# A change to a kernel

A Trainium2 kernel in raw Bass. Each change is traced through the code before it is run; then its result is given, and at the end why.

## The inputs

From the reference program:

~~~python
kernel_name = 'mk_macaron_d2_jaxref_r8_84f7f8'
~~~

The reference program's inputs, by name, type and shape:

~~~text
L0_attn_x: float32 [2, 1024, 128]
L0_attn_Wq: float32 [128, 128]
L0_attn_Wk: float32 [128, 128]
L0_attn_Wv: float32 [128, 128]
L0_attn_Wo: float32 [128, 128]
L0_attn_Wg: float32 [16, 128]
L0_attn_bg: float32 [16]
L0_ffn_Wr: float32 [128, 8]
L0_ffn_br: float32 [8]
L0_ffn_W1: float32 [8, 128, 128]
L0_ffn_b1: float32 [8, 128]
L0_ffn_W2: float32 [8, 128, 128]
L0_ffn_b2: float32 [8, 128]
L1_attn_Wq: float32 [128, 128]
L1_attn_bq: float32 [128]
L1_attn_Wk: float32 [128, 128]
L1_attn_bk: float32 [128]
L1_attn_Wv: float32 [128, 128]
L1_attn_bv: float32 [128]
L1_attn_gamma: float32 [128]
L1_attn_beta: float32 [128]
L1_ffn_Wr: float32 [128, 8]
L1_ffn_W1: float32 [8, 128, 512]
L1_ffn_b1: float32 [8, 512]
L1_ffn_W2: float32 [8, 512, 128]
L1_ffn_b2: float32 [8, 128]
~~~

## The kernel

This version passes the check below. Parts that the changes do not touch are left out, as marked.

~~~python
from contextlib import ExitStack
import concourse.bass as bass
from concourse import mybir
ALU = mybir.AluOpType
ACT = mybir.ActivationFunctionType
AX = mybir.AxisListType
F32 = mybir.dt.float32
BF16 = mybir.dt.bfloat16
U32 = mybir.dt.uint32
I32 = mybir.dt.int32
P = 128
B, S = 2, 1024
N = B * S
T = N // P
TB = S // P
E = 8
CAP = N // E
F1 = 512
FB = F1 // P
NT = T + E - 1
H, DH = 16, 8
EPS = 1e-5
QSCALE = DH ** -0.5
BIG = 65536.0
WB = F1 + FB * P + FB
SL = 8
NG = H // 4
GR = B * NG
PAIRS = 9
KQ = PAIRS * DH
MR = KQ
Q3R = 3
HQ = TB // 2
NPT = 12
SI = 1
MI = 3
LEAD = 0
VD = 1
VG = 2
NBB = 3
STEPS = [(0, j) for j in range(TB)] + [(1, j) for j in range(TB)]
NS = len(STEPS)
Z0 = 3
ZSTEPS = [GR // 2 * NS + Z0 + n for n in range(16)]
COLS = {}
def _columns():
    at = 0
    for name, width in (
        ("ident", P), ("tri", P), ("r8", P), ("r16", P), ("e256", P), ("jt", P), ("ti", NT * E), ("ids", T + 1),
        ("f0_wr", E), ("f0_br", E), ("f0_b1", E), ("f1_wr", E), ("a0_bg", 1), ("a1_bq", 1), ("a1_bk", 1),
        ("f0_w1", E * P), ("f0_w2", E * P), ("f0_b2", E * P),
        ("a0_wq", P), ("a0_wk", P), ("a0_wg", P), ("a0_wv", DH * P), ("a0_wo", P), ("hsum", 2 * 32),
        ("a1_wq", P), ("a1_wk", P), ("a1_wv", P), ("a1_bv", P), ("a1_gamma", P), ("a1_beta", P),
    ):
        COLS[name] = (at, width)
        at += width
    return at
NCOL = _columns()
EARLY = COLS["f0_w1"][0]
FFN0 = COLS["a0_wq"][0]
def head_of(group, g):
    u, ab = (group % NG) // 2, group % 2
    return 8 * u + 2 * g + ab
def units_of(group):
    return [(4 * group + g, h) for h in range(2) for g in range(4)]
def tiles_of_unit(h):
    return range(HQ * h, HQ * (h + 1))
def attention_turns():
    turns, last = [], None
    for hh, h in [x for G in range(GR) for x in units_of(G)]:
        for n, i in enumerate(tiles_of_unit(h)):
            turns.append(("A", hh, i))
            if n == SI and last:
                turns.append(("S", *last))
            if n == MI and last:
                turns.append(("M", *last))
        last = (hh, h)
    return turns + [("S", *last), ("M", *last)]
# ... lines 79 to 107 left out
def macaron_kernel(nc, x_in, params, f1_pack, f1_b2, out):
    with ExitStack() as ctx:
        def sb(name, shape, dt=F32):
            return ctx.enter_context(nc.sbuf_tensor(name, shape, dt))
        def sem(name):
            return ctx.enter_context(nc.semaphore(name))
        X = sb("X", [P, T, P])
        XN = sb("XN", [P, T, P + 1])
        XNT = sb("XNT", [P, N])
        C = sb("C", [P, NCOL])
        TRI = sb("TRI", [P, P], BF16)
        ONES = sb("ONES", [P, P], BF16)
        IDB = sb("IDB", [P, P], BF16)
        STATS = sb("STATS", [P, T, 6])
        MV = sb("MV", [P, T, 2])
        RSTD = sb("RSTD", [P, T])
        EPS1 = sb("EPS1", [P, 1])
        FILL = sb("FILL", [P, P + 1])
        MT = sb("MT", [P, 4, P], BF16)
        B2 = sb("B2", [P, E * P])
        LG = sb("LG", [P, T, E])
        LMAX = sb("LMAX", [P, T])
        EX = sb("EX", [P, T, E])
        SUM = sb("SUM", [P, T])
        GATE = sb("GATE", [P, T])
        HIT = sb("HIT", [P, T * E])
        NTH = sb("NTH", [P, T * E])
        MASK = sb("MASK", [P, E, T])
        MASKB = sb("MASKB", [P, E * T], BF16)
        INCL = sb("INCL", [P, E * T])
        POS = sb("POS", [P, E * T])
        PRD = sb("PRD", [P, E, T])
        SLOT = sb("SLOT", [P, T])
        PLACE = sb("PLACE", [P, T])
        KEPT = sb("KEPT", [P, T])
        SCAT = sb("SCAT", [P, T])
        GATH = sb("GATH", [P, T])
        EFF = sb("EFF", [P, T])
        CMP = sb("CMP", [P, E, T])
        TILES = sb("TILES", [P, E])
        ENDS = sb("ENDS", [P, E])
        BASE = sb("BASE", [P, E])
        CMP2 = sb("CMP2", [P, NT, E])
        OWNER = sb("OWNER", [P, NT])
        OWNERI = sb("OWNERI", [P, NT], I32)
        SCATI = sb("SCATI", [P, T], U32)
        GATHI = sb("GATHI", [P, T], U32)
        ARENA = sb("ARENA", [P, 32768])
        class Carve:
            def __init__(self):
                self.at = 0
            def __call__(self, *shape):
                size = 1
                for s in shape:
                    size *= s
                a = ARENA[:, self.at:self.at + size]
                self.at += size
                assert self.at <= 32768
                return a
            def bf(self, size):
                a = ARENA[:, self.at:self.at + size // 2].bitcast(BF16)
                self.at += size // 2
                assert self.at <= 32768
                return a
        WEIGHTS = 32768 - E * WB
        WT = ARENA[:, WEIGHTS:WEIGHTS + E * WB]
        m = Carve()
        XG = m(T * P).rearrange("p (t d) -> p t d", t=T)
        YG = m(T * P).rearrange("p (t d) -> p t d", t=T)
        XS = m(NT * (P + 1)).rearrange("p (t d) -> p t d", t=NT)
        XST = m(NT * P)
        EO = m(NT * P).rearrange("p (t d) -> p t d", t=NT)
        HB = m(2 * F1).rearrange("p (r f) -> p r f", r=2)
        HG = m(2 * F1).rearrange("p (r f) -> p r f", r=2)
# ... lines 182 to 184 left out
        KT = m(N)
        QT = m(N)
        GT = m(N)
        RL = m(2 * 512).rearrange("p (r n) -> p r n", r=2)
        EXQ = m(2 * 512).rearrange("p (r n) -> p r n", r=2)
        KV = m(2 * S).rearrange("p (r n) -> p r n", r=2)
        ST = m(2 * S).rearrange("p (r n) -> p r n", r=2)
        QS = m(8 * S).rearrange("p (r n) -> p r n", r=8)
        Y = m(2 * S).rearrange("p (b n) -> p b n", b=2)
        m = Carve()
        Q3 = m.bf(Q3R * 4 * S).rearrange("p (r g n) -> p r g n", r=Q3R, g=4)
        K3 = m.bf(Q3R * 4 * S).rearrange("p (r g n) -> p r g n", r=Q3R, g=4)
        SPLIT = m.at
        PT = m(NPT * 512).rearrange("p (r n) -> p r n", r=NPT)
        MD = m(NPT * P).rearrange("p (r n) -> p r n", r=NPT)
        ZT = m(2 * S).rearrange("p (r n) -> p r n", r=2)
        m.at = max(m.at, SPLIT + 2 * 1024 + 2 * 3 * N // 2)
        V9 = m(T * H * 9).rearrange("p (t h j) -> p t h j", t=T, h=H)
        BQS = m(1)
        ONE8 = m(32)
        NM = m(4 * TB).rearrange("p (r i) -> p r i", r=4)
        NMR = m(4 * TB).rearrange("p (r i) -> p r i", r=4)
        M3 = m.bf(4 * 3 * TB).rearrange("p (r c) -> p r c", r=4)
        RD = m(32).rearrange("p (c g) -> p c g", g=4)
        assert m.at <= WEIGHTS
        sp0 = ARENA[:, SPLIT:SPLIT + 2 * 1024 + 2 * 3 * N // 2]
        QF = sp0[:, 0:1024].rearrange("p (r n) -> p r n", r=2)
        RF = sp0[:, 1024:2048].rearrange("p (r n) -> p r n", r=2)
        PART = sp0[:, 2048:].bitcast(BF16).rearrange("p (w a n) -> p w a n", w=2, a=3)
        Z = XNT[:, :].rearrange("p (t d) -> p t d", t=T)
        PS = ctx.enter_context(nc.psum_tensor("PS", [P, 8, 512], F32))
        sx = [nc.dram_tensor("slots_x", [T * P, P], F32, kind="Internal").ap()] * 2
        sx += [nc.dram_tensor(f"slots_x{k}", [NT * P, P + 1], F32, kind="Internal").ap() for k in (2, 3)]
        sy = nc.dram_tensor("slots_y", [T * P, P], F32, kind="Internal").ap()
        ty = nc.dram_tensor("tokens_y", [N, P], F32, kind="Internal").ap()
        qd = nc.dram_tensor("q_parts", [H, 3, DH, N], BF16, kind="Internal").ap()
        kd = nc.dram_tensor("k_parts", [H, 3, DH, N], BF16, kind="Internal").ap()
        def col(name, k=None, n=None):
            at, width = COLS[name]
            if k is None:
                return C[:, at:at + width]
            return C[:, at + k:at + k + n]
        x_loaded = [sem(f"x_loaded{c}") for c in range(4)]
        early_loaded = sem("early_loaded")
        ffn0_loaded = sem("ffn0_loaded")
        rest_loaded = sem("rest_loaded")
        consts_made = sem("consts_made")
        fill_made = sem("fill_made")
        eps_made = sem("eps_made")
        ids_made = sem("ids_made")
        slots_filled = [sem(f"slots_filled{k}") for k in range(4)]
        y_loaded = [sem(f"y_loaded{c}") for c in range(4)]
        y_scattered = sem("y_scattered")
        dve_step = sem("dve_step")
        pool_step = sem("pool_step")
        act_step = sem("act_step")
        var_ready = sem("var_ready")
        std_ready = sem("std_ready")
        xn_ready = sem("xn_ready")
        xt_turned = sem("xt_turned")
        xt_copied = sem("xt_copied")
        logits_done = sem("logits_done")
        lg_ready = sem("lg_ready")
        ex_ready = sem("ex_ready")
        mask_ready = sem("mask_ready")
        counts_done = sem("counts_done")
        index_ready = sem("index_ready")
        gath_ready = sem("gath_ready")
        owner_ready = sem("owner_ready")
        xg_ready = sem("xg_ready")
        scattered = sem("scattered")
        xs_loaded = [sem(f"xs_loaded{k}") for k in range(6)]
        xs_turned = sem("xs_turned")
        xs_copied = sem("xs_copied")
        hid_done = sem("hid_done")
        hid_biased = sem("hid_biased")
        hid_active = sem("hid_active")
        eo_done = sem("eo_done")
        eo_copied = sem("eo_copied")
        eo_stored = sem("eo_stored")
        w_loaded = sem("w_loaded")
        w1_copied = sem("w1_copied")
        gathered = [sem(f"gathered{k}") for k in range(T)]
        x_updated = sem("x_updated")
        g_done = sem("g_done")
        g_ready = sem("g_ready")
        qk_done = sem("qk_done")
        exq_done = sem("exq_done")
        qk_ready = sem("qk_ready")
        v_done = sem("v_done")
        kv_done = sem("kv_done")
        state_done = sem("state_done")
        qs_done = sem("qs_done")
        sums_done = sem("sums_done")
        y_copied = sem("y_copied")
        lin_done = sem("lin_done")
        proj_done = sem("proj_done")
        qf_done = sem("qf_done")
        part0_done = sem("part0_done")
        parts_done = sem("parts_done")
        parts_stored = [sem(f"parts_stored{b}") for b in range(B)]
        vproj_done = sem("vproj_done")
        v9_ones = sem("v9_ones")
        v9_ready = sem("v9_ready")
        ones_loaded = sem("ones_loaded")
        one8_made = sem("one8_made")
        ring_loaded = [sem(f"ring_loaded{k}") for k in range(Q3R)]
        a_scores = sem("a_scores")
        a_max = sem("a_max")
        m_split = sem("m_split")
        m_turned = sem("m_turned")
        m_copied = sem("m_copied")
        m_rows = [sem(f"m_rows{k}") for k in range(4)]
        b_scores = sem("b_scores")
        b_exp = sem("b_exp")
        b_masked = sem("b_masked")
        pv_done = sem("pv_done")
        z_copied = sem("z_copied")
        z_turned = sem("z_turned")
        z_scaled = sem("z_scaled")
        out_stored = sem("out_stored")
        x_rows = x_in.rearrange("(t p) d -> p t d", p=P)
        out_rows = out.rearrange("(t p) d -> p t d", p=P)
        sx_rows = [a.rearrange("(t p) d -> p t d", p=P) for a in sx]
        ty_rows = ty.rearrange("(t p) d -> p t d", p=P)
        sy_rows = sy.rearrange("(t p) d -> p t d", p=P)
        STAGES = (("ffn0", 0, 0), ("lin", 1, None), ("ffn0", 2, 1), ("ffn1", 3, 2), ("soft", 4, None), ("ffn1", 5, 3))
        def tiles_of(kind):
            return T if kind == "ffn0" else NT
        def chunks_of(kind):
            n = tiles_of(kind)
            return [(a, min(a + 4, n)) for a in range(0, n, 4)]
        def before(k, per0, per1):
            return min(k, 2) * per0 + max(k - 2, 0) * per1
        plan = attention_plan()
        turns = [x for x in plan if x[0] in "AT"]
        ring = [x for x in plan if x[0] in "BM"]
        ring_number = {x: n for n, x in enumerate(ring)}
        scores = [x for x in turns if x[0] == "A"]
        score_number = {x: n for n, x in enumerate(scores)}
        maxima = [x[1:] for x in plan if x[0] == "M"]
        maxima_number = {x: n for n, x in enumerate(maxima)}
        last_scores = {}
        for hh, h in maxima:
            last_scores[hh, h] = score_number["A", hh, tiles_of_unit(h)[-1]]
        def last_unit(hh):
            return max(n for n, x in enumerate(maxima) if x[0] == hh)
        def rows_stored(hh, h):
            return 16 * sum(x[0] % 4 == hh % 4 for x in maxima[:maxima_number[hh, h] + 1])
        turn_number = {x: n for n, x in enumerate(turns)}
        def columns(m):
            half, j = STEPS[m % NS]
            if half == 0:
                return 4 * P, (P * j if j < HQ else None)
            return 4 * P, (P * (j - HQ) if j >= HQ else None)
        def unit_columns(h):
            return 3 * HQ * h, 3 * HQ
        def masked_before(m):
            return 4 * (2 * HQ * (m // NS) + sum(columns(k)[1] is not None for k in range(m % NS)))
        def head_number(hh):
            G, g = divmod(hh, 4)
            return G // NG, head_of(G, g)
        block = ctx.enter_context(nc.Block())
        @block.sync
        def _(sp):
            for a in range(0, T, 4):
                sp.dma_start(X[:, a:a + 4, :], x_rows[:, a:a + 4, :]).then_inc(x_loaded[a // 4], 16)
            sp.wait_ge(x_loaded[3], 16)
            sp.dma_start(C[:, EARLY:FFN0], params[:, EARLY:FFN0]).then_inc(ffn0_loaded, 16)
            sp.wait_ge(fill_made, 2)
            for k, n, width in ((0, T, P), (2, NT, P + 1), (3, NT, P + 1)):
                sp.dma_start(sx_rows[k], FILL[:, 0:width].unsqueeze(1).to_broadcast([P, n, width])
                             ).then_inc(slots_filled[k], 16)
            sp.dma_start(C[:, FFN0:NCOL], params[:, FFN0:NCOL]).then_inc(rest_loaded, 16)
            for e in range(E):
                sp.dma_start(WT[:, e * WB:(e + 1) * WB], f1_pack[e]).then_inc(w_loaded, 16)
            sp.dma_start(B2[:, :], f1_b2[:, :]).then_inc(w_loaded, 16)
            def moe(kind, k):
                sp.wait_ge(scattered, 16 * T * (k + 1))
                for c, (a, b) in enumerate(chunks_of(kind)):
                    width = P if kind == "ffn0" else P + 1
                    sp.dma_start(XS[:, a:b, 0:width], sx_rows[k][:, a:b, :]).then_inc(xs_loaded[c], 16)
                if kind == "ffn0":
                    for e in range(E):
                        sp.wait_ge(eo_copied, before(k, E, NT) + e + 1)
                        sp.dma_start(sy_rows[:, 2 * e:2 * e + 2, :], EO[:, 2 * e:2 * e + 2, :]).then_inc(eo_stored, 16)
                    return
                sp.wait_ge(y_scattered, 16 * NT * (k - 1))
                for c in range(T // 4):
                    sp.dma_start(YG[:, 4 * c:4 * c + 4, :], ty_rows[:, 4 * c:4 * c + 4, :]).then_inc(y_loaded[c], 16)
            def soft():
                def store_parts(b, w):
                    sp.wait_ge(parts_done, 2 * (2 * b + w + 1))
                    half = slice(b * S, (b + 1) * S)
                    for a in range(3):
                        sp.dma_start((qd, kd)[w][:, a, :, half], PART[:, w, a, half]).then_inc(parts_stored[b], 16)
                def load_group(G):
                    sp.wait_ge(parts_stored[G // NG], 6 * 16)
                    b, ring = G // NG, G % Q3R
                    u, ab = (G % NG) // 2, G % 2
                    heads = slice(8 * u + ab, 8 * u + ab + 7, 2)
                    for c in range(3):
                        row = 3 * DH * c
                        q = qd[heads, :, :, b * S:(b + 1) * S].rearrange("g a d n -> (a d) g n")
                        sp.dma_start(Q3[row:row + 3 * DH, ring, :, :], q).then_inc(ring_loaded[ring], 16)
                        k = kd[heads, c, :, b * S:(b + 1) * S].rearrange("g d n -> d g n")
                        for a in range(3):
                            sp.dma_start(K3[row + DH * a:row + DH * (a + 1), ring, :, :], k
                                         ).then_inc(ring_loaded[ring], 16)
                store_parts(0, 0)
                store_parts(0, 1)
                load_group(0)
                for r in range(3):
                    sp.dma_start(K3[MR + r:MR + r + 1, :, :, :].rearrange("o r g n -> o (r g n)"),
                                 ONES[0:Q3R * 4 * S // P, :]).then_inc(ones_loaded, 16)
                store_parts(1, 0)
                store_parts(1, 1)
                for G in range(1, Q3R):
                    load_group(G)
                for x in plan:
                    if x[0] == "M":
                        _, hh, h = x
                        G, g = divmod(hh, 4)
                        tiles = tiles_of_unit(h)
                        sp.wait_ge(m_copied, maxima_number[hh, h] + 1)
                        sp.dma_start(Q3[MR:MR + 3, G % Q3R, g, tiles[0] * P:(tiles[-1] + 1) * P],
                                     MT[0:3 * len(tiles), hh % 4, :]).then_inc(m_rows[hh % 4], 16)
                    if x[0] == "V" and x[1] % NS == NS - 1:
                        G = x[1] // NS
                        if G + Q3R < GR:
                            sp.wait_ge(pv_done, NS * (G + 1))
                            load_group(G + Q3R)
            for kind, ln, k in STAGES:
                if kind in ("ffn0", "ffn1"):
                    moe(kind, k)
                elif kind == "soft":
                    soft()
            for t in range(0, T, 4):
                sp.wait_ge(x_updated, T * 3 + t + 4)
                sp.dma_start(out_rows[:, t:t + 4, :], X[:, t:t + 4, :]).then_inc(out_stored, 16)
            sp.wait_ge(out_stored, 16 * T // 4)
        @block.tensor
        def _(pe):
            ident = col("ident")
            def norm_turned(ln, kind):
                wr = col("f0_wr" if kind == "ffn0" else "f1_wr")
                def logits(c):
                    pe.wait_ge(xt_copied, 4 * ln + c + 1)
                    for t in range(4 * c, 4 * c + 4):
                        i = nc.tensor.matmul(PS[:, 2, t * E:(t + 1) * E], XNT[:, t * P:(t + 1) * P], wr,
                                             start=True, stop=True)
                    return i
                def gates(c):
                    pe.wait_ge(rest_loaded, 16)
                    pe.wait_ge(xt_copied, 4 * ln + c + 1)
                    nc.tensor.matmul(PS[:, 4 + c, :], col("a0_wg"), XNT[:, c * 512:(c + 1) * 512],
                                     start=True, stop=True).then_inc(g_done, 1)
                if ln == 5:
                    pe.wait_ge(z_scaled, GR)
                for c in range(T // 4):
                    pe.wait_ge(xn_ready, T * ln + 4 * c + 4)
                    if 4 * ln + c >= 2:
                        pe.wait_ge(xt_copied, 4 * ln + c - 1)
                    for t in range(4 * c, 4 * c + 4):
                        i = nc.tensor.transpose(PS[:, c % 2, (t % 4) * P:(t % 4 + 1) * P], XN[:, t, 0:P], ident)
                    i.then_inc(xt_turned, 1)
                    if kind in ("ffn0", "ffn1") and c >= 1:
                        logits(c - 1)
                    if kind == "lin" and c >= 1:
                        gates(c - 1)
                if kind == "lin":
                    gates(T // 4 - 1)
                if kind in ("ffn0", "ffn1"):
                    logits(T // 4 - 1).then_inc(logits_done, 1)
            def moe(kind, ln, k):
                pe.wait_ge(mask_ready, k + 1)
                nc.tensor.matmul(PS[:, 3, 0:P], TRI[:, :], MASKB[:, :], start=True, stop=True)
                nc.tensor.matmul(PS[:, 3, P:2 * P], ONES[:, :], MASKB[:, :], start=True,
                                 stop=True).then_inc(counts_done, 1)
                chunks = chunks_of(kind)
                nb = before(k, len(chunks_of("ffn0")), len(chunks_of("ffn1")))
                def turn(c):
                    a, b = chunks[c]
                    pe.wait_ge(xs_loaded[c], 16 * (k + 1 if c < 4 else k - 1))
                    if c >= 2:
                        pe.wait_ge(xs_copied, nb + c - 1)
                    for t in range(a, b):
                        i = nc.tensor.transpose(PS[:, c % 2, (t - a) * P:(t - a + 1) * P], XS[:, t, 0:P], ident)
                    i.then_inc(xs_turned, 1)
                base = before(k, E, NT)
                if kind == "ffn0":
                    pe.wait_ge(ffn0_loaded, 16)
                    w1, w2 = col("f0_w1"), col("f0_w2")
                    def up(e):
                        pe.wait_ge(xs_copied, nb + e // 2 + 1)
                        if e >= 2:
                            pe.wait_ge(hid_active, base + e - 1)
                        nc.tensor.matmul(PS[:, 4 + e % 2, 0:CAP], w1[:, e * P:(e + 1) * P],
                                         XST[:, e * CAP:(e + 1) * CAP], start=True, stop=True).then_inc(hid_done, 1)
                    def down(e):
                        pe.wait_ge(hid_active, base + e + 1)
                        if e >= 2:
                            pe.wait_ge(eo_copied, base + e - 1)
                        for s in range(2):
                            i = nc.tensor.matmul(PS[:, 6 + e % 2, s * P:(s + 1) * P],
                                                 HG[:, e % 2, s * P:(s + 1) * P],
                                                 w2[:, e * P:(e + 1) * P], start=True, stop=True)
                        i.then_inc(eo_done, 1)
                    turn(0)
                    turn(1)
                    for e in range(E):
                        if e % 2 == 0 and e // 2 + 2 < len(chunks):
                            turn(e // 2 + 2)
                        up(e)
                        if e >= 1:
                            down(e - 1)
                    down(E - 1)
                    return
                pe.wait_ge(w_loaded, 16 * (E + 1))
                pe.wait_ge(owner_ready, k - 1)
                owner = {}
                def up1(i):
                    n = (k - 2) * NT + i
                    owner[i] = pe.value_load(OWNERI[0:1, i:i + 1], min_val=0, max_val=E - 1)
                    pe.wait_ge(xs_copied, nb + i // 4 + 1)
                    pe.wait_ge(w1_copied, n + 1)
                    if i >= 2:
                        pe.wait_ge(hid_biased, n - 1)
                    for f in range(FB):
                        ins = nc.tensor.matmul(PS[:, 4 + i % 2, f * P:(f + 1) * P],
                                               W1[:, i % 2, f * P:(f + 1) * P],
                                               XST[:, i * P:(i + 1) * P], start=True, stop=True)
                    ins.then_inc(hid_done, 1)
                def down1(i):
                    pe.wait_ge(hid_active, base + i + 1)
                    if i >= 2:
                        pe.wait_ge(eo_copied, base + i - 1)
                    o = PS[:, 6 + i % 2, 0:P]
                    for f in range(FB):
                        ins = nc.tensor.matmul(o, HG[:, i % 2, f * P:(f + 1) * P],
                                               WT[:, bass.ds(owner[i] * WB + F1 + f * P, P)], start=(f == 0),
                                               stop=(f == FB - 1))
                    ins.then_inc(eo_done, 1)
                turn(0)
                turn(1)
                for i in range(NT):
                    if i % 4 == 0 and i // 4 + 2 < len(chunks):
                        turn(i // 4 + 2)
                    up1(i)
                    if i >= 1:
                        down1(i - 1)
                down1(NT - 1)
            def linear(ln):
                pe.wait_ge(xt_copied, 4 * ln + 4)
                pe.wait_ge(rest_loaded, 16)
                def features(n):
                    w, c = n % 2, n // 2
                    if n >= 4:
                        pe.wait_ge(g_ready, n - 3)
                    bank = (2, 3, 0, 1, 4, 5, 6, 7)[n]
                    nc.tensor.matmul(PS[:, bank, :], col(("a0_wk", "a0_wq")[w]),
                                     XNT[:, c * 512:(c + 1) * 512], start=True, stop=True).then_inc(qk_done, 1)
                def values(n):
                    b, j = divmod(n, DH)
                    if n >= 2:
                        pe.wait_ge(kv_done, n - 1)
                    else:
                        pe.wait_ge(exq_done, 4)
                    for c in range(2):
                        i = nc.tensor.matmul(PS[:, 2 * (n % 2) + c, :], col("a0_wv", j * P, P),
                                             XNT[:, b * S + c * 512:b * S + (c + 1) * 512], start=True, stop=True)
                    i.then_inc(v_done, 1)
                def sums(n):
                    b, r = divmod(n, 2)
                    pe.wait_ge(exq_done, 8)
                    pe.wait_ge(qs_done, 4 * (n + 1))
                    for c in range(2):
                        for q in range(4):
                            i = nc.tensor.matmul(PS[32 * q:32 * q + 32, 4 + 2 * b + c, :], col("hsum", 32 * r, 32),
                                                 QS[:, (4 * n + q) % 8, c * 512:(c + 1) * 512],
                                                 start=(r == 0), stop=(r == 1), skip_group_check=True)
                    i.then_inc(sums_done, 1)
                def project(b):
                    pe.wait_ge(y_copied, 2 * (b + 1))
                    for c in range(2):
                        for t in range(4 * c, 4 * c + 4):
                            i = nc.tensor.matmul(PS[:, 4 + 2 * b + c, (t % 4) * P:(t % 4 + 1) * P],
                                                 Y[:, b, t * P:(t + 1) * P], col("a0_wo"), start=True, stop=True)
                        i.then_inc(lin_done, 1)
                for n in range(8):
# ... lines 575 to 583 left out
                project(1)
            def soft(ln):
                pe.wait_ge(xt_copied, 4 * ln + 4)
                for n in range(8):
                    c, w = 2 * (n // 4) + n % 2, n // 2 % 2
                    if n >= 4:
                        pe.wait_ge(qf_done, n - 3)
                    nc.tensor.matmul(PS[:, n % 4, :], col(("a1_wq", "a1_wk")[w]),
                                     XNT[:, c * 512:(c + 1) * 512], start=True, stop=True).then_inc(proj_done, 1)
                for c in range(4):
                    for t in range(4 * c, 4 * c + 4):
                        i = nc.tensor.matmul(PS[:, 4 + c, (t % 4) * P:(t % 4 + 1) * P],
                                             XNT[:, t * P:(t + 1) * P], col("a1_wv"), start=True, stop=True)
                    i.then_inc(vproj_done, 1)
                pe.wait_ge(qf_done, 8)
                pe.wait_ge(one8_made, 1)
                def wait_slot(n):
                    if n < 2:
                        return
                    kind, k, i = turns[n - 2]
                    if kind == "A":
                        pe.wait_ge(a_max, score_number["A", k, i] + 1)
                    else:
                        pe.wait_ge(z_scaled, 2 * k + i + 1)
                def wait_ring(x):
                    n = ring_number[x]
                    if n < NBB:
                        return
                    kind, k, i = ring[n - NBB]
                    if kind == "M":
                        pe.wait_ge(m_copied, maxima_number[k, i] + 1)
                    else:
                        pe.wait_ge(b_exp, 4 * k + i + 1)
                begun = set()
                pe.wait_ge(v9_ready, 4)
                for x in plan:
# ... lines 620 to 627 left out
                    if kind == "A":
# ... lines 629 to 632 left out
                        for c in range(2):
                            ins = nc.tensor.matmul(PS[:, slot + c, :], Q3[0:KQ, G % Q3R, g, i * P:(i + 1) * P],
                                                   K3[0:KQ, G % Q3R, g, c * 512:(c + 1) * 512],
                                                   start=True, stop=True)
                        ins.then_inc(a_scores, 1)
                    elif kind == "M":
                        pe.wait_ge(m_split, maxima_number[k, i] + 1)
                        at, width = unit_columns(i)
                        o = PS[0:width, bank, 0:P // 2].bitcast(BF16)
                        nc.tensor.transpose(o, M3[:, k % 4, at:at + width], IDB[:, :]).then_inc(m_turned, 1)
                    elif kind == "T":
                        pe.wait_ge(z_copied, 4 * (k + 1))
                        for c in range(8 * i, 8 * i + 8):
                            src = ZT[:, :, :].rearrange("p a (r c) -> p c a r", c=16)[:, c]
                            ins = nc.tensor.transpose(PS[:, slot + (c % 8) // 4, (c % 4) * P:(c % 4 + 1) * P],
                                                      src, ident)
                        ins.then_inc(z_turned, 1)
                    elif kind == "B":
# ... lines 651 to 656 left out
                        w = columns(k)[0]
                        nc.tensor.matmul(PS[:, bank, 0:w], K3[0:MR + 3, G % Q3R, i, j * P:(j + 1) * P],
                                         Q3[0:MR + 3, G % Q3R, i, half * 512:half * 512 + w], start=True, stop=True
                                         ).then_inc(b_scores, 1)
                    elif kind == "V":
# ... lines 662 to 675 left out
                        for lo, hi, what in parts:
                            if what == "masked":
                                pe.wait_ge(b_masked, masked_before(k + 1))
                            for g in range(4):
# ... lines 680 to 685 left out
                                elif what == "masked":
                                    v, width, probs = v[:, 0:DH], DH, MD[:, r, :]
                                ins = nc.tensor.matmul(PS[32 * g:32 * g + width, 7, lo:hi], v, probs,
                                                       start=(what == "denominator" and st in (0, TB)),
                                                       stop=(j == TB - 1), skip_group_check=True)
                        ins.then_inc(pv_done, 1)
            pe.wait_ge(early_loaded, 16)
            pe.wait_ge(consts_made, 3)
            for kind, ln, k in STAGES:
                norm_turned(ln, kind)
                if kind in ("ffn0", "ffn1"):
                    moe(kind, ln, k)
                elif kind == "lin":
                    linear(ln)
                else:
                    soft(ln)
        @block.scalar
        def _(act):
# ... lines 704 to 706 left out
            def std(c):
                nonlocal stds
                stds += 1
                act.wait_ge(var_ready, stds)
                nc.scalar.activation(RSTD[:, 4 * c:4 * c + 4], MV[:, 4 * c:4 * c + 4, 1], ACT.Sqrt,
                                     bias=EPS1[:, :]).then_inc(std_ready, 1)
            def copy_y(b):
                act.wait_ge(sums_done, 2 * (b + 1))
                for c in range(2):
                    nc.scalar.copy(Y[:, b, c * 512:(c + 1) * 512], PS[:, 4 + 2 * b + c, :]).then_inc(y_copied, 1)
            def norm_turned(ln, after_soft):
                ahead = ln in (0, 2, 4)
                if ahead:
                    std(0)
                for c in range(T // 4):
                    if ahead and c + 1 < T // 4:
                        std(c + 1)
                    if ln == 2 and c == 0:
                        copy_y(1)
                    if after_soft and c >= T // 8:
                        std(c)
                    if not ahead and (not after_soft or c >= T // 8):
                        std(c)
                    act.wait_ge(xt_turned, 4 * ln + c + 1)
                    nc.scalar.copy(XNT[:, c * 512:(c + 1) * 512], PS[:, c % 2, :]).then_inc(xt_copied, 1)
            def moe(kind, k):
                act.wait_ge(lg_ready, k + 1)
                nc.scalar.activation(EX[:, :, :], LG[:, :, :], ACT.Exp).then_inc(ex_ready, 1)
                chunks = chunks_of(kind)
                nb = before(k, len(chunks_of("ffn0")), len(chunks_of("ffn1")))
                def copy_turned(c):
                    a, b = chunks[c]
                    act.wait_ge(xs_turned, nb + c + 1)
                    nc.scalar.copy(XST[:, a * P:b * P], PS[:, c % 2, 0:(b - a) * P]).then_inc(xs_copied, 1)
                copy_turned(0)
                copy_turned(1)
                base = before(k, E, NT)
                if kind == "ffn0":
                    for e in range(E):
                        if e % 2 == 0 and e // 2 + 2 < len(chunks):
                            copy_turned(e // 2 + 2)
                        act.wait_ge(hid_done, base + e + 1)
                        if e >= 2:
                            act.wait_ge(eo_done, base + e - 1)
                        nc.scalar.activation(HG[:, e % 2, 0:CAP], PS[:, 4 + e % 2, 0:CAP], ACT.Relu,
                                             bias=col("f0_b1", e, 1)).then_inc(hid_active, 1)
                    return
                act.wait_ge(w_loaded, 16 * (E + 1))
                act.wait_ge(owner_ready, k - 1)
                def copy_w1(i):
                    owner = act.value_load(OWNERI[0:1, i:i + 1], min_val=0, max_val=E - 1)
                    if i >= 2:
                        act.wait_ge(hid_done, base + i - 1)
                    nc.scalar.copy(W1[:, i % 2, :], WT[:, bass.ds(owner * WB, F1)]).then_inc(w1_copied, 1)
                copy_w1(0)
                for i in range(NT):
                    if i + 1 < NT:
                        copy_w1(i + 1)
                    if i % 4 == 0 and i // 4 + 2 < len(chunks):
                        copy_turned(i // 4 + 2)
                    act.wait_ge(hid_biased, (k - 2) * NT + i + 1)
                    if i >= 2:
                        act.wait_ge(eo_done, base + i - 1)
                    nc.scalar.activation(HG[:, i % 2, :], HB[:, i % 2, :], ACT.Gelu).then_inc(hid_active, 1)
# ... lines 771 to 785 left out
            def soft():
# ... lines 787 to 799 left out
                for x in plan:
# ... lines 801 to 824 left out
                    elif kind == "V" and k % NS in (TB - 1, NS - 1):
# ... lines 826 to 829 left out
                        nc.scalar.copy(ZT[:, G % 2, half * 512:(half + 1) * 512], PS[:, 7, :]).then_inc(z_copied, 1)
            for kind, ln, k in STAGES:
                norm_turned(ln, ln == 5)
                if kind in ("ffn0", "ffn1"):
                    moe(kind, k)
# ... lines 835 to 839 left out
        def _(dve):
            steps = [0]
            def link(ins):
                steps[0] += 1
                ins.then_inc(dve_step, 1)
                dve.wait_ge(dve_step, steps[0])
            stds = 0
            def stats(src, t):
                return nc.vector.bn_stats(STATS[:, t, :], src[:, t, :])
            def variances(c, last_stats):
                nonlocal stds
                link(last_stats)
                for t in range(4 * c, 4 * c + 4):
                    last = nc.vector.bn_aggr(MV[:, t, :], STATS[:, t, :])
                last.then_inc(var_ready, 1)
                stds += 1
                return stds
            def inverse(c, number):
                dve.wait_ge(std_ready, number)
                r = RSTD[:, 4 * c:4 * c + 4]
                link(nc.vector.reciprocal(r, r))
            def norm(c, last_stats):
                inverse(c, variances(c, last_stats))
            def write_xn(c):
                for t in range(4 * c, 4 * c + 4):
                    nc.vector.tensor_scalar(XN[:, t, 0:P], X[:, t, :], MV[:, t, 0:1], RSTD[:, t:t + 1],
                                            ALU.subtract, ALU.mult).then_inc(xn_ready, 1)
# ... lines 867 to 880 left out
            def constants():
                dve.wait_ge(early_loaded, 16)
                nc.vector.tensor_copy(TRI[:, :], col("tri")).then_inc(consts_made, 1)
                nc.vector.tensor_copy(IDB[:, :], col("ident")).then_inc(consts_made, 1)
                nc.vector.memset(ONES[:, :], 1.0).then_inc(consts_made, 1)
                ids = col("ids")
                nc.vector.tensor_copy(FILL[:, P:P + 1].bitcast(U32), ids[:, T:T + 1]).then_inc(fill_made, 1)
                nc.vector.tensor_copy(XN[:, :, P:P + 1].rearrange("p t o -> p (t o)").bitcast(U32), ids[:, 0:T]
                                      ).then_inc(ids_made, 1)
            def after_load(c):
                if c == 1:
                    constants()
                dve.wait_ge(x_loaded[c], 16)
                for t in range(4 * c, 4 * c + 4):
                    last = stats(X, t)
                return last
            def add_expert(k, t):
                if k < 2:
                    dve.wait_ge(gathered[t], 16 * (k + 1))
                else:
                    dve.wait_ge(y_loaded[t // 4], 16 * (k - 1))
                nc.vector.scalar_tensor_tensor(out=X[:, t, :], in0=YG[:, t, :], scalar=EFF[:, t:t + 1],
                                               in1=X[:, t, :], op0=ALU.mult, op1=ALU.add).then_inc(x_updated, 1)
            def after_moe(k, c):
                for t in range(4 * c, 4 * c + 4):
                    add_expert(k, t)
                    if t > 4 * c:
                        dve.wait_ge(x_updated, T * k + t)
                        stats(X, t - 1)
                dve.wait_ge(x_updated, T * k + t + 1)
                return stats(X, t)
            def after_linear(c):
                dve.wait_ge(lin_done, c + 1)
                xt = X[:, 4 * c:4 * c + 4, :]
                link(nc.vector.tensor_tensor(xt, xt, PS[:, 4 + c, :].rearrange("p (t d) -> p t d", t=4), ALU.add))
                for t in range(4 * c, 4 * c + 4):
                    last = stats(X, t)
                return last
            def input_added(c):
                four = slice(4 * c, 4 * c + 4)
                link(nc.vector.tensor_tensor(Z[:, four, :], Z[:, four, :], XN[:, four, 0:P], ALU.add))
            def stats_of(src, c):
                for t in range(4 * c, 4 * c + 4):
                    last = stats(src, t)
                return last
            def scaled(c):
                for t in range(4 * c, 4 * c + 4):
                    last = nc.vector.scalar_tensor_tensor(out=Z[:, t, :], in0=Z[:, t, :], scalar=MV[:, t, 0:1],
                                                          in1=col("a1_gamma"), op0=ALU.subtract, op1=ALU.mult)
                link(last)
            def shifted(c):
                for t in range(4 * c, 4 * c + 4):
                    last = nc.vector.scalar_tensor_tensor(out=Z[:, t, :], in0=Z[:, t, :], scalar=RSTD[:, t:t + 1],
                                                          in1=col("a1_beta"), op0=ALU.mult, op1=ALU.add)
                link(last)
            def attention_added(c):
                four = slice(4 * c, 4 * c + 4)
                link(nc.vector.tensor_tensor(X[:, four, :], X[:, four, :], Z[:, four, :], ALU.add))
            def after_soft(c):
                dve.wait_ge(z_scaled, GR)
                input_added(c)
                norm(c, stats_of(Z, c))
                scaled(c)
                shifted(c)
                attention_added(c)
                return stats_of(X, c)
# ... lines 947 to 970 left out
            def over_e(a):
                return a.rearrange("p (t e) -> p e t", e=E)
# ... lines 973 to 1054 left out
                    def biased(i):
                        owner[i] = dve.value_load(OWNERI[0:1, i:i + 1], min_val=0, max_val=E - 1)
                        dve.wait_ge(hid_done, base + i + 1)
                        if i >= 2:
                            dve.wait_ge(hid_active, base + i - 1)
                        b1 = WT[:, bass.ds(owner[i] * WB + F1 + FB * P, FB)].unsqueeze(2).to_broadcast([P, FB, P])
                        nc.vector.tensor_tensor(HB[:, i % 2, :].rearrange("p (f n) -> p f n", f=FB),
                                                PS[:, 4 + i % 2, :].rearrange("p (f n) -> p f n", f=FB), b1,
                                                ALU.add).then_inc(hid_biased, 1)
# ... lines 1064 to 1071 left out
                def feature_map(n):
                    w, c = n % 2, n // 2
                    dve.wait_ge(exq_done, n + 1)
                    nc.vector.scalar_tensor_tensor(out=(KT, QT)[w][:, c * 512:(c + 1) * 512], in0=EXQ[:, n % 2, :],
                                                   scalar=1.0, in1=RL[:, n % 2, :], op0=ALU.min, op1=ALU.add
                                                   ).then_inc(qk_ready, 1)
# ... lines 1078 to 1080 left out
                def products(n):
                    b = n // DH
                    dve.wait_ge(v_done, n + 1)
                    if n >= 2:
                        dve.wait_ge(state_done, n - 1)
                    dve.wait_ge(qk_ready, 4 * (b + 1))
                    ps = PS[:, 2 * (n % 2):2 * (n % 2) + 2, :].rearrange("p c n -> p (c n)")
                    nc.vector.tensor_tensor(KV[:, n % 2, :], KT[:, b * S:(b + 1) * S], ps, ALU.mult
                                            ).then_inc(kv_done, 1)
# ... lines 1090 to 1101 left out
            def soft():
# ... lines 1103 to 1110 left out
                dve.wait_ge(v9_ones, 1)
                for c in range(4):
                    dve.wait_ge(vproj_done, c + 1)
                    nc.vector.tensor_tensor(
                        V9[:, 4 * c:4 * c + 4, :, 0:DH],
                        PS[:, 4 + c, :].rearrange("p (t h j) -> p t h j", t=4, h=H),
                        col("a1_bv").rearrange("p (h j) -> p h j", h=H).unsqueeze(1).to_broadcast([P, 4, H, DH]),
                        ALU.add).then_inc(v9_ready, 1)
                z_steps = 0
                for x in plan:
                    kind, k, i = x
                    if kind == "A":
                        slot = 2 * (turn_number[x] % 2)
                        dve.wait_ge(a_scores, score_number[x] + 1)
                        if k >= 4 and i == 0:
                            dve.wait_ge(m_split, last_unit(k - 4) + 1)
                        nc.vector.tensor_reduce(NM[:, k % 4, i:i + 1],
                                                PS[:, slot:slot + 2, :].rearrange("p b n -> p (b n)"),
                                                AX.X, ALU.max, negate=True).then_inc(a_max, 1)
                    elif kind == "Z":
                        first_batch(k)
                    elif kind == "T":
                        slot = 2 * (turn_number[x] % 2)
                        dve.wait_ge(z_turned, 2 * k + i + 1)
                        tile0 = 4 * k
                        zz = Z[:, tile0:tile0 + 4, 64 * i:64 * i + 64].rearrange("p g (c j) -> p c g j", j=DH)
                        ps = PS[:, slot:slot + 2, :].rearrange("p b (c g w) -> p (b c) g w", g=4, w=32)
                        if 2 * k + i >= 1:
                            dve.wait_ge(z_scaled, 2 * k + i)
                        link(nc.vector.reciprocal(RD[:, :, :], ps[:, :, :, 8]))
                        nc.vector.tensor_tensor(zz, ps[:, :, :, 0:DH],
                                                RD[:, :, :].unsqueeze(3).to_broadcast([P, 8, 4, DH]),
                                                ALU.mult).then_inc(z_scaled, 1)
            before_norm = after_load
            for kind, ln, k in STAGES:
                normed(before_norm, ln in (0, 2, 4))
                if kind in ("ffn0", "ffn1"):
                    moe(kind, k)
                    def before_norm(c, k=k):
                        return after_moe(k, c)
                elif kind == "lin":
                    linear()
                    before_norm = after_linear
                else:
                    soft()
                    before_norm = after_soft
            for t in range(T):
                add_expert(3, t)
        @block.gpsimd
        def _(pool):
            def moe(kind, k):
                pool.wait_ge(index_ready, k + 1)
                src = XG if kind == "ffn0" else XN
                slots = tiles_of(kind) * P
                pool.wait_ge(slots_filled[k if k > 1 else 0], 16)
                for t in range(T):
                    if kind == "ffn0":
                        pool.wait_ge(xg_ready, T * k + t + 1)
                    pool.indirect_dma_start(sx[k], bass.IndirectOffsetOnAxis(ap=SCATI[:, t:t + 1], axis=0),
                                            src[:, t, :], None, bounds_check=slots - 1, oob_is_err=False
                                            ).then_inc(scattered, 16)
                if kind == "ffn1":
                    for i in range(NT):
                        pool.wait_ge(eo_copied, before(k, E, NT) + i + 1)
                        pool.indirect_dma_start(ty, bass.IndirectOffsetOnAxis(ap=XS[:, i, P:P + 1].bitcast(U32), axis=0),
                                                EO[:, i, :], None, bounds_check=N - 1, oob_is_err=False
                                                ).then_inc(y_scattered, 16)
                    return
                pool.wait_ge(gath_ready, k + 1)
                pool.wait_ge(eo_stored, 16 * before(k + 1, E, NT))
                for t in range(T):
                    pool.indirect_dma_start(YG[:, t, :], None, sy[0:slots, :],
                                            bass.IndirectOffsetOnAxis(ap=GATHI[:, t:t + 1], axis=0),
                                            bounds_check=slots - 1, oob_is_err=False).then_inc(gathered[t], 16)
            def linear():
                for n in range(B * DH):
                    b = n // DH
                    pool.wait_ge(qk_ready, 4 * (b + 1))
                    pool.wait_ge(state_done, n + 1)
                    if n >= 8:
                        pool.wait_ge(sums_done, n // 4 - 1)
                    nc.gpsimd.tensor_tensor(QS[:, n % 8, :], QT[:, b * S:(b + 1) * S], ST[:, n % 2, :], ALU.mult
                                            ).then_inc(qs_done, 1)
            def soft():
                pool.wait_ge(x_updated, T * 3)
                nc.gpsimd.memset(V9[:, :, :, DH:DH + 1], 1.0).then_inc(v9_ones, 1)
                nc.gpsimd.memset(ONE8[:, :], 0.0).then_inc(pool_step, 1)
                pool.wait_ge(pool_step, 1)
                nc.gpsimd.memset(ONE8[:, DH:DH + 1], 1.0).then_inc(one8_made, 1)
                step = 1
                def then(ins):
                    nonlocal step
                    step += 1
                    ins.then_inc(pool_step, 1)
                    pool.wait_ge(pool_step, step)
                for x in plan:
                    kind, k, i = x
                    if kind == "S":
                        pool.wait_ge(a_max, last_scores[k, i] + 1)
                        if k >= 4:
                            pool.wait_ge(m_turned, last_unit(k - 4) + 1)
                        tiles, (at, width) = tiles_of_unit(i), unit_columns(i)
                        n = len(tiles)
                        nm, rest = NM[:, k % 4, tiles[0]:tiles[-1] + 1], NMR[:, k % 4, tiles[0]:tiles[-1] + 1]
                        m0, m1, m2 = (M3[:, k % 4, at + r * n:at + (r + 1) * n] for r in range(3))
                        then(nc.gpsimd.tensor_copy(m0, nm))
                        then(nc.gpsimd.tensor_tensor(rest, nm, m0, ALU.subtract))
                        then(nc.gpsimd.tensor_copy(m1, rest))
                        nc.gpsimd.tensor_tensor(m2, rest, m1, ALU.subtract).then_inc(m_split, 1)
                    if kind == "B":
                        _, diag = columns(k)
                        if diag is None:
                            continue
                        n = 4 * k + i
                        pool.wait_ge(b_exp, n + 1)
                        nc.gpsimd.affine_select(out=MD[:, n % NPT, :], in_=PT[:, n % NPT, diag:diag + P],
                                                compare_op=ALU.is_ge, fill=0.0, base=0, pattern=[[-1, P]],
                                                channel_multiplier=1).then_inc(b_masked, 1)
            nc.gpsimd.memset(EPS1[:, :], EPS).then_inc(eps_made, 1)
            nc.gpsimd.memset(FILL[:, 0:P], 0.0).then_inc(fill_made, 1)
            pool.wait_ge(ids_made, 1)
            for kind, ln, k in STAGES:
                if kind in ("ffn0", "ffn1"):
                    moe(kind, k)
# ... lines 1235 to 1238 left out
def kernel(**inputs):
# ... lines 1240 to 1245 left out
    def rows(v):
        return np.broadcast_to(v.reshape(1, -1), (P, v.size))
    k, q = np.arange(P)[:, None], np.arange(P)[None, :]
    w1, w2 = g["L1_ffn_W1"], g["L1_ffn_W2"]
    part = {
        "ident": (k == q).astype(f), "tri": -(k > q).astype(f),
        "r8": rows((np.arange(P) % E != 0).astype(f)), "r16": rows((np.arange(P) % T != 0).astype(f)),
        "e256": rows((np.arange(P) // T * CAP).astype(f)), "jt": rows((np.arange(P) % T * P).astype(f)),
# ... lines 1254 to 1271 left out
    for name, (_, width) in COLS.items():
# ... lines 1273 to 1280 left out
    args = [nc.dram_tensor(n, a.shape, F32, kind="ExternalInput").ap() for n, a in arrays.items()]
    args.append(nc.dram_tensor("out_dram", (N, P), F32, kind="ExternalOutput").ap())
# ... lines 1283 to 1286 left out
~~~

## The check

Each version is built for the chip and then run in the instruction-level simulator with its race detector on. The run must end, and the outputs must be finite and agree with the reference within bounds. A version can fail by a data race, a semaphore race, a deadlock, NaN or inf, wrong values, a read of memory that it has not written, or a refusal by the build. The simulator fills memory that was never written with NaN and refuses most reads of bytes that still belong to an earlier tile. The race detector takes semaphore waits and drains, with what follows from them, as order. Queue order serves between TensorE's matmuls and transposes, except in the row-tile case below; on another engine it does not order a compute instruction's write after an earlier compute instruction's read, whatever the distance. It also counts as data races, when nothing orders them, two engines on one PSUM bank and 32-partition quadrant, reads included; two matmuls from different row tiles of one tiling mode into one bank and quadrant; and two Pool instructions in which different Q7 cores both read or both write the same 16 partitions, the cores being counted from each operand's start partition. A wait on an engine's compute instruction covers its earlier compute instructions. Most reads of SBUF or PSUM bytes last written under another tensor's name are refused, padding included.

## Change 1, to the kernel above

~~~diff
--- before.py
+++ after.py
@@ -426,6 +426,9 @@
         @block.tensor
         def _(pe):
             ident = col("ident")
+            def keep_busy(times):
+                for _ in range(times):
+                    nc.tensor.matmul(PS[:, 3, 0:P], ident, ident, start=True, stop=True)
             def norm_turned(ln, kind):
                 wr = col("f0_wr" if kind == "ffn0" else "f1_wr")
                 def logits(c):
@@ -441,7 +444,12 @@
                                      start=True, stop=True).then_inc(g_done, 1)
                 if ln == 5:
                     pe.wait_ge(z_scaled, GR)
+                moes_done = {1: 1, 3: 2, 4: 3}.get(ln)
                 for c in range(T // 4):
+                    if moes_done:
+                        for t in range(4 * c, 4 * c + 4):
+                            pe.wait_ge(x_updated, T * (moes_done - 1) + t + 1)
+                            keep_busy(2)
                     pe.wait_ge(xn_ready, T * ln + 4 * c + 4)
                     if 4 * ln + c >= 2:
                         pe.wait_ge(xt_copied, 4 * ln + c - 1)
@@ -471,6 +479,10 @@
                     for t in range(a, b):
                         i = nc.tensor.transpose(PS[:, c % 2, (t - a) * P:(t - a + 1) * P], XS[:, t, 0:P], ident)
                     i.then_inc(xs_turned, 1)
+                for t in range(T // 2, T + 1):
+                    pe.wait_ge(scattered, 16 * (T * k + t))
+                    keep_busy(3)
+                keep_busy(5)
                 base = before(k, E, NT)
                 if kind == "ffn0":
                     pe.wait_ge(ffn0_loaded, 16)
~~~

### Trace

1. The diff, hunk by hunk.
 - Hunk 1 adds `keep_busy(times)`: `times` matmuls of `ident` by `ident` into `PS[:, 3, 0:P]`, with no increment.
 - Hunk 2, in the PE `norm_turned`, for ln 1, 3, 4: per tile a wait on `x_updated`, then two such matmuls.
 - Hunk 3, in the PE `moe` after `def turn`: for t = 8..16 a wait `scattered >= 16 * (T * k + t)` and three matmuls each, then five more. It runs for both kinds.

2. Operands of `keep_busy`. `ident` is `col("ident")`, fp32 in SBUF, covered by `pe.wait_ge(early_loaded, 16)` before the stage loop. The output is 128 fp32 columns, 512 of the 2048 bytes of bank 3, written by TensorE into PSUM. Each matmul has `start=True, stop=True`, so it leaves no group open. Legal.

3. Hunk 2 values. T = 16.
 - ln = 1: `moes_done` 1, waits 1..16; c = 0 waits 1, 2, 3, 4, a middle trip c = 2 waits 9..12, the last c = 3 waits 13..16.
 - ln = 3: waits 17..32. ln = 4: waits 33..48.
 - Every increment of `x_updated` is on DVE's `scalar_tensor_tensor` in `add_expert(k, t)`, k = 0, 1, 2 for these.
 Could PE wait for something that needs PE first? Chunk c of `after_moe` must run before chunk c is normalised, and PE already waits `xn_ready, T * ln + 4 * c + 4`. The gathers behind `add_expert` need `eo_stored` or `y_scattered`, fed by `down` or `down1` matmuls issued earlier. No cycle appears in the printed lines. The increments come from one engine in order, so each value has one meaning.

4. Bank 3 during hunk 2. Its earlier content is the counts of the preceding moe. DVE must have used them to make the indices, and `x_updated` comes later on DVE. The next user, `features(1)` on bank 3 in `linear` or n = 3 in `soft`, is a TensorE write after TensorE writes at the same full-array tile, in queue order. At ln = 3 and 4, logits go to bank 2 and turned tiles to banks 0 and 1. No second engine is seen on bank 3 there.

5. Bank 3 during hunk 3. The counts are written to columns 0:P and P:2P, ending in `counts_done`; DVE then reads them. Does `keep_busy` overwrite before the read? The first matmul is behind `scattered >= 16 * (16k + 8)`. Pool issues no scatter of stage k before `pool.wait_ge(index_ready, k + 1)`, and the slot indices come from these counts. The exact DVE reads are in the left-out part of `moe`, so a read later than `index_ready` cannot be excluded or asserted.

6. Could hunk 3 hang? The scatters wait on `index_ready`, `slots_filled`, and for ffn0 `xg_ready`; the producers need from PE only `logits_done` and `counts_done`, both already issued. 16 DMAs per stage give 16 * 16 * (k + 1) in all, so the last wait is reachable: 256 at k = 0.

7. What does an intermediate value of `scattered` mean? At k = 0 Pool runs `for t in range(T)` with `indirect_dma_start(...).then_inc(scattered, 16)`. Between the calls stands only `pool.wait_ge(xg_ready, T * k + t + 1)`, a DVE signal; no wait on `scattered` separates them. So up to 16 DMAs are in flight on one semaphore. PE's first wait is 128 of an eventual 256, the next 144, a middle one 192, then 240, and the last 256.
 The Trainium skill (DMA: Bandwidth & Descriptors) says each of the 16 engines posts its own +1, that they finish independently, and that with two DMAs in flight on one semaphore a later one's early completions can fill an earlier one's count. So 128 can be met by increments of DMA 0..7 or partly by DMA 8 and later.

8. Does anything close that? Issue order on Pool does not: by the same page nothing orders DMAs across the 16 engines. The existing wait `sp.wait_ge(scattered, 16 * T * (k + 1))` asks for the whole total, where all increments are needed. `gathered[k]`, `xs_loaded[k]`, `x_loaded[c]` and `y_loaded[c]` are split per transfer or chunk, so they avoid partial counts. The eight new waits t = 8..15 are met by different increments. That PE uses no scattered data does not alter what the wait can be met by.

9. Later stages: at k = 1, 2, 3 the partial values 16 * (16k + 8..15) repeat the pattern; stage boundaries are at full totals and are sound.

10. Weighing. The ambiguous waits on `scattered` are met in the first moe, k = 0, on every schedule. The bank 3 clash with a late DVE read is only possible and rests on unseen lines. Results would stay right, since bank 3 is scratch by then. Forecast: a semaphore race at PE's `scattered >= 128`.

Verdict before the run: it fails with a semaphore race (chance of passing: 7 in 100).

### Result

The version failed with a semaphore race.

~~~text
SemaphoreRace: PE (I-453) waits for semaphore $137 scattered >= 128, which can be met by Pool (I-12891) (incremented it to 16), Pool (I-12895) (incremented it to 32), Pool (I-12899) (incremented it to 48), Pool (I-12903) (incremented it to 64), Pool (I-12907) (incremented it to 80), Pool (I-12911) (incremented it to 96), Pool (I-12915) (incremented it to 112), Pool (I-12919) (incremented it to 128) and also by Pool (I-12923) (incremented it to 144), Pool (I-12927) (incremented it to 160), Pool (I-12931) (incremented it to 176), Pool (I-12935) (incremented it to 192), Pool (I-12939) (incremented it to 208), Pool (I-12943) (incremented it to 224), Pool (I-12947) (incremented it to 240), Pool (I-12951) (incremented it to 256): on hardware the wait may pass after either.
~~~

## Trying a fix

Steps 7 and 8 of the trace found this fault: the wait `scattered >= 128` on PE is the first one of hunk 3, at k = 0, t = 8. Pool's increments to 16 through 128 are those of its first eight scatters, and 144 through 256 those of the other eight, all possibly in flight.

~~~diff
--- before.py
+++ after.py
@@ -253,5 +253,7 @@
         owner_ready = sem("owner_ready")
         xg_ready = sem("xg_ready")
-        scattered = sem("scattered")
+        scattered = [sem(f"scattered{g}") for g in range(T // 2 + 1)]
+        def landed(g, k):
+            return 16 * (k + 1) * (T // 2 if g == 0 else 1)
         xs_loaded = [sem(f"xs_loaded{k}") for k in range(6)]
         xs_turned = sem("xs_turned")
@@ -361,5 +363,6 @@
             sp.dma_start(B2[:, :], f1_b2[:, :]).then_inc(w_loaded, 16)
             def moe(kind, k):
-                sp.wait_ge(scattered, 16 * T * (k + 1))
+                for g in range(T // 2 + 1):
+                    sp.wait_ge(scattered[g], landed(g, k))
                 for c, (a, b) in enumerate(chunks_of(kind)):
                     width = P if kind == "ffn0" else P + 1
@@ -480,6 +483,6 @@
                         i = nc.tensor.transpose(PS[:, c % 2, (t - a) * P:(t - a + 1) * P], XS[:, t, 0:P], ident)
                     i.then_inc(xs_turned, 1)
-                for t in range(T // 2, T + 1):
-                    pe.wait_ge(scattered, 16 * (T * k + t))
+                for g in range(T // 2 + 1):
+                    pe.wait_ge(scattered[g], landed(g, k))
                     keep_busy(3)
                 keep_busy(5)
@@ -1181,5 +1184,5 @@
                     pool.indirect_dma_start(sx[k], bass.IndirectOffsetOnAxis(ap=SCATI[:, t:t + 1], axis=0),
                                             src[:, t, :], None, bounds_check=slots - 1, oob_is_err=False
-                                            ).then_inc(scattered, 16)
+                                            ).then_inc(scattered[max(t - T // 2 + 1, 0)], 16)
                 if kind == "ffn1":
                     for i in range(NT):
~~~

Group 0 counts the first eight scatters and is awaited only at 128 * (k + 1); each later scatter has its own semaphore, awaited at 16 * (k + 1). Every wait thus needs all increments issued so far, and the next stage's follow it. PE keeps its nine pacing points. The printed semaphores grow by eight, from 114 to 122. The risks are a left-out user of `scattered`, and a DVE read of bank 3 after `index_ready`; neither seems likely. Chance of passing: 84 in 100.

The patched version passed the check.

The run confirms that nine semaphores, each awaited at a full stage total, remove the ambiguity in the simulator; the patched version was not run on a chip. The patch cures the fault and keeps all three hunks of change 1, hunk 3 with its waits moved to the new semaphores, for eight more semaphores. "Every wait thus needs all increments issued so far" is false: it needs those on its own semaphore, and `scattered[0]` passes without the later eight scatters. The risks named for left-out lines did not show.

## Why change 1 failed

The deciding rule is in the message and in the Trainium skill's DMA page: engines finish independently, so a later DMA's increments can fill an earlier one's count. The old SP wait was protected by asking for the full total, which needs every increment up to and including its stage.

On a chip the partial wait really can pass early, but the printed code shows no wrong result from it. The value still needs at least one stage-k increment, so it follows `index_ready`. The matmuls only write scratch in bank 3, and `turn` waits on `xs_loaded`. Harmlessness is not run, and the DVE reads of bank 3 in `moe` are left out.

The trace in hindsight. The forecast was right. Steps 7 and 8 decided it, with the right cause and the right first wait. Step 4 is false in "At ln = 3 and 4, logits go to bank 2": ln = 4 is `soft` and issues no logits; among those two only ln = 3 does. Its list of next users of bank 3 is also incomplete: at ln = 3 the next is the counts matmul of `moe`, again a TensorE write in queue order. Step 5 rested on left-out DVE lines and left the bank 3 doubt open. The patched version keeps bank 3 matmuls behind `scattered[0]`, also after `index_ready`, and the check reported no conflict there. It keeps the `x_updated` waits too, and ends, which agrees with step 3 on no cycle in the simulator.

To carry over. When a change adds a wait on a semaphore that several DMAs in flight share, check each increment that the value does not count: it must be ordered after the wait, or after all the increments that the wait counts. Where neither holds, order the later DMAs so, wait for a total that counts them too, or give each group its own semaphore, even if the waiter reads none of the data.
